# A change to a kernel

A Trainium2 kernel in raw Bass. Each change is traced through the code before it is run; then its result is given, and at the end why.

## The inputs

The reference program's inputs, by name, type and shape:

~~~text
x: float32 [32, 128, 128]
ctx_1024: float32 [32, 120, 128]
fside_BxSxS2_0: float32 [32, 128, 120]
mask_1x1xSxS2_bk0: bool [1, 1, 128, 120]
mask_BxS2_bf0: bool [32, 120]
g_xattn: float32 [2]
g_ffn: float32 [2]
L0_xattn_w_q: float32 [128, 128]
L0_xattn_w_k: float32 [128, 128]
L0_xattn_w_v: float32 [128, 128]
L0_xattn_w_o: float32 [128, 128]
L0_ffn_gate_w: float32 [64, 128]
L0_ffn_gate_b: float32 [64]
L0_ffn_w1: float32 [64, 88, 128]
L0_ffn_w2: float32 [64, 128, 88]
L0_ffn_w3: float32 [64, 88, 128]
L0_ffn_ws1: float32 [176, 128]
L0_ffn_ws2: float32 [128, 176]
L0_ffn_ws3: float32 [176, 128]
L1_xattn_in_proj_weight: float32 [384, 128]
L1_xattn_in_proj_bias: float32 [384]
L1_xattn_out_w: float32 [128, 128]
L1_xattn_out_b: float32 [128]
L1_xattn_head_scales: float32 [16]
L1_ffn_Wr: float32 [128, 8]
L1_ffn_W1: float32 [8, 128, 512]
L1_ffn_b1: float32 [8, 512]
L1_ffn_W2: float32 [8, 512, 128]
L1_ffn_b2: float32 [8, 128]
~~~

## The kernel

This version passes the check below. Parts that the changes do not touch are left out, as marked.

~~~python
from contextlib import ExitStack
import concourse.bass as bass
from concourse import mybir
F32 = mybir.dt.float32
BF16 = mybir.dt.bfloat16
F32R = mybir.dt.float32r
U32 = mybir.dt.uint32
I32 = mybir.dt.int32
U8 = mybir.dt.uint8
ALU = mybir.AluOpType
ACT = mybir.ActivationFunctionType
AX = mybir.AxisListType
B, S, D = 32, 128, 128
KV = 120
H, DK = 16, 8
G = 4
N = B * S
E0, K0, CAP, I0 = 64, 6, 64, 88
SI = 2 * I0
E1, I1 = 8, 512
K1 = N * 2 // E1
EPS = 1e-5
NEG = -1e9
# ... lines 24 to 30 stand in the diff
PAY1 = D + E1
class Steps:
    def __init__(self, eng, sem, per_batch, b, base=0):
        self.eng, self.sem, self.per_batch, self.b, self.k, self.base = eng, sem, per_batch, b, 0, base
    def then(self, instruction, apart=False):
        self.k += 1
        instruction.then_inc(self.sem, 1)
        value = self.b * self.per_batch + self.k + self.base
        if apart:
            Apart.wait(self.eng, self.sem, value)
        else:
            self.eng.wait_ge(self.sem, value)
    def note(self, instruction):
        self.k += 1
        instruction.then_inc(self.sem, 1)
    def settle(self, apart=False):
        value = self.b * self.per_batch + self.k + self.base
        if apart:
            Apart.wait(self.eng, self.sem, value)
        else:
            self.eng.wait_ge(self.sem, value)
    def end(self):
        assert self.k == self.per_batch, (self.k, self.per_batch)
class Chain(Steps):
# ... lines 55 to 58 left out
    def end(self):
        Chain.made = self.k
class Apart:
    set_up = None
    @classmethod
    def wait(cls, eng, event, value):
        if not isinstance(value, int) or value > 0:
            if not isinstance(value, int):
                eng.lower_val(value)
            eng.wait_ge(cls.set_up, 1)
# ... lines 69 to 86 stand in the diff
    return tile[:, bass.ds(b, 1), :].rearrange("p o d -> p (o d)")
def row(dram, b):
    if isinstance(b, int):
        return dram[b]
    return dram[bass.ds(b, 1)].rearrange("o p d -> (o p) d")
def at_col(tile, b):
    if isinstance(b, int):
# ... lines 94 to 98 left out
    return x.rearrange("p (r j d) -> p r j d", r=G, j=G)
def setup_block(nc, t, d, sem, ps):
    loaded, gates = (sem(x) for x in ("weights_loaded", "gates_ready"))
    t.ctx_loaded = sem("ctx_loaded_0")
# ... lines 103 to 109 stand in the diff
        (t.gateT, d.gateT),
    ]
    t.later = later = [
# ... lines 113 to 117 left out
    def tokens(q):
        return t.X[:, 4 * q:4 * q + 4, :], d.x[4 * q:4 * q + 4].rearrange("b p d -> p b d")
    with nc.Block() as block:
        @block.sync
        def _(sp):
# ... lines 123 to 127 left out
            sp.sem_inc(Apart.set_up, 1)
            sp.wait_ge(loaded, n_first)
        @block.tensor
        def _(pe):
            pe.wait_ge(perm_made, 1)
            nc.tensor.matmul(ps[0][:, 0:2], t.perm[:], t.qkvb[:, 0:2], start=True, stop=True).then_inc(permuted, 1)
        @block.gpsimd
        def _(pool):
            c = Steps(pool, consts, 0, 0)
            select = lambda out, op, fill, base, pattern, cm: c.then(nc.gpsimd.affine_select(
                out=out, in_=out, compare_op=op, fill=fill, base=base, pattern=pattern, channel_multiplier=cm))
# ... lines 139 to 147 stand in the diff
                c.then(nc.gpsimd.memset(t.headcols[:, i, i * DK:(i + 1) * DK], 1.0))
            c.then(nc.gpsimd.memset(t.minus_half[:], -0.5))
            nc.gpsimd.iota(t.iota_s[:], pattern=[[1, K1]], base=0, channel_multiplier=0).then_inc(numbered, 1)
            c.then(nc.gpsimd.memset(t.zeros[:], 0.0))
            t.consts_made = c.k
# ... lines 153 to 163 left out
        def _(dve):
            c = Chain(dve)
            c.then(nc.vector.memset(t.Vb[:], 0.0))
            dve.wait_ge(loaded, n_first)
            c.then(nc.vector.tensor_scalar(t.mask0[:], t.mask_u8[:], NEG, -NEG, ALU.mult, ALU.add))
# ... lines 169 to 175 stand in the diff
            dve.wait_ge(permuted, 1)
            c.then(nc.vector.tensor_copy(t.qkb[:], ps[0][:, 0:2]))
            c.then(nc.vector.tensor_scalar(t.qbs[:], t.qkb[:, 0:1], -DK ** -0.5, None, ALU.mult))
            dve.wait_ge(gates, 1)
            c.end()
def attention_block(nc, L, t, d, sem_, ps):
    def sem(name):
        return sem_(f"{name}_{L}")
    ev = Named()
    ev.ctx_loaded = t.ctx_loaded if L == 0 else sem("ctx_loaded")
    ev.rows_stored = sem("rows_stored")
    ev.stats1 = sem("stats1")
    ev.xn = sem("xn")
    ev.xT = sem("xT")
# ... lines 190 to 196 stand in the diff
    ev.mins = sem("mins")
    ev.exped = sem("exped")
    ev.turned = sem("turned")
    ev.pt_dve = sem("pt_dve")
    ev.pt_act = sem("pt_act")
    ev.pv = sem("pv")
    ev.out = sem("out")
    ev.proj = sem("proj")
    ev.resid = sem("resid")
    ev.stats2 = sem("stats2")
    ev.xn2 = sem("xn2")
    ev.xT2 = sem("xT2")
    ev.xT2c = sem("xT2c")
    ev.logits = sem("logits")
    ev.negmax = sem("negmax")
    ev.rexp = sem("rexp")
    ev.payload = sem("payload")
    ev.v0, ev.v1, ev.v4, ev.p1, ev.p2 = t.chains
    base = (lambda per_batch0: 0) if L == 0 else (lambda per_batch0: B * per_batch0)
    if L == 0:
        ev.shares = sem("shares")
        ev.v5 = sem("choice_chain")
        ev.xkept = sem("xkept")
        ev.sel = sem("sel")
        ev.sel_kept = sem("sel_kept")
        ev.cleared = sem("choices_cleared")
    else:
        ev.rstd1 = sem("rstd1")
        ev.bias_loaded = sem("bias_loaded")
        ev.bias_parts = sem("bias_parts")
        ev.p0 = sem("p0")
        ev.p3 = sem("p3")
        ev.y_loaded = sem("expert_rows_loaded")
        ev.ysum = sem("ysum")
        ev.y_used = sem("y_used")
        ev.outb = sem("outb")
        ev.sums_cleared = sem("sums_cleared")
    wq, wk, wv, wo = t.wqT[L], t.wkT[L], t.wvT[L], t.woT[L]
    sc_w = E0 if L == 0 else E1
    M, PV, TB, SC = ps[0], ps[1], ps[2:4], ps[4:8]
    xT_ps, xT2_ps = M[:, 0:S], M[:, S:2 * S]
    q_ps, k_ps, v_ps = M[:, 0:S], M[:, S:S + KV], M[0:KV, S + KV:S + KV + D]
# ... lines 239 to 243 left out
    def used(eng, event, value):
        if not isinstance(value, int) or value > 0:
            eng.wait_ge(event, value)
    def heads(bank):
        return bank[:, 0:G * KV].rearrange("p (j k) -> p j k", j=G)
    with nc.Block() as block:
        @block.sync
        def _(sp):
            def load(b, u):
                Apart.wait(sp, ev.ctx_loaded, b * 16)
# ... lines 254 to 257 left out
            def load_bias(b, u):
                Apart.wait(sp, ev.bias_loaded, b * 16)
                used(sp, ev.bias_parts, b - 1)
                sp.dma_start(t.fb[:, u, :], row(d.fside, b)).then_inc(ev.bias_loaded, 16)
            def clear_sums(b):
                sp.dma_start(row(d.sums, b).rearrange("p (x c) -> p x c", x=2),
                             t.zeros[:, 0:4 * D].unsqueeze(1).broadcast_to([S, 2, 4 * D])).then_inc(ev.sums_cleared, 16)
            def load_choices(b, u):
                Apart.wait(sp, ev.y_loaded, b * 16)
                used(sp, ev.ysum, b - 1)
                sp.dma_start(t.yrows[:, u, :], row(d.choices, b)).then_inc(ev.y_loaded, 16)
            def store_rows(b, v):
                Apart.wait(sp, ev.payload, b + 1)
                if L == 0:
                    Apart.wait(sp, ev.shares, b + 1)
                    used(sp, ev.rows_stored, 16 * b)
                    sp.dma_start(row(d.rows0, b), t.payload[:, v, 0:PAY0]).then_inc(ev.rows_stored, 16)
                else:
                    used(sp, ev.rows_stored, 16 * b)
                    sp.dma_start(row(d.rows, b), t.payload[:, v, 0:PAY1]).then_inc(ev.rows_stored, 16)
            def step(i, k):
# ... lines 279 to 290 left out
                        sp.dma_start(tile[:], src).then_inc(t.rest_loaded, 16)
                if on(i, 0) is not None:
                    if L == 0:
# ... lines 294 to 302 stand in the diff
        def _(pe):
            def transpose_x(b, u):
                pe.wait_ge(ev.xn, b + 1)
# ... lines 306 to 318 left out
            def biases(b, u, r):
                if L == 1:
                    pe.wait_ge(ev.bias_parts, b + 1)
                used(pe, ev.exped, G * (b - 1) + r + 1)
                parts = [t.mask0[:]] if L == 0 else [t.bp[:, u, x, :] for x in range(2)]
                for x, part in enumerate(parts):
# ... lines 325 to 339 stand in the diff
                    used(pe, ev.pt_act, 2 * (b - 1) + r + 1)
                else:
                    pe.wait_ge(ev.pt_dve, 2 * b + r - 1)
                for j in range(G):
                    mm = nc.tensor.transpose(TB[r % 2][0:KV, S * j:S * j + S], t.P[:, r, j, :], t.ident[:])
                mm.then_inc(ev.turned, 1)
            def values(b, v, r):
# ... lines 347 to 350 left out
                if r == 0:
                    used(pe, ev.resid, b)
                    Apart.wait(pe, ev.v_kept, b + 1)
                for out, col in ((pv_ps, None), (sum_ps, t.headcols)):
                    for j in range(G):
                        w = t.Vb[0:KV, v, j, 32 * r:32 * r + 32] if col is None else col[0:KV, r, :]
                        mm = nc.tensor.matmul(out[32 * j:32 * j + 32, :], w,
                                              t.PT[0:KV, r, S * j:S * j + S], start=(r == 0 and col is None),
                                              stop=(r == G - 1), skip_group_check=True)
                mm.then_inc(ev.pv, 1)
            def project_out(b, u):
                pe.wait_ge(ev.out, b + 1)
                if L == 0 and isinstance(b, int) and b == BIAS_AT:
                    pe.wait_ge(t.constants, t.consts_made + t.value_bias_made)
                    nc.tensor.matmul(bias_ps, t.wq_in[1][:], t.woT[1][:], start=True, stop=True)
                nc.tensor.matmul(o_ps, t.oT[:, u, :], wo[:], start=True, stop=True).then_inc(ev.proj, 1)
            def step(i, k):
                u, w = k % 2, (k + 1) % 2
                here, before, after = on(i, 0), on(i, -1), on(i, 1)
# ... lines 370 to 398 left out
                if here is not None:
                    turn(here, 2)
                if after is not None:
                    biases(after, w, 2)
                if before is not None:
                    project_out(before, w)
# ... lines 405 to 423 stand in the diff
                    v_ps.rearrange("p (j r d) -> p j r d", j=G, r=G), ACT.Copy).then_inc(ev.v_kept, 1)
            def on_logits(b):
                return b - 5 if not isinstance(b, int) or b >= 5 else None
            def exponentials(b, r):
                act.wait_ge(ev.mins, G * b + r + 1)
                used(act, ev.turned, G * (b - 1) + r + 1)
                for j in range(G):
                    e = nc.scalar.activation(t.P[:, r, j, :], heads(SC[r])[:, j, :], ACT.Exp,
                                             bias=t.mx[:, G * r + j:G * r + j + 1], scale=-1.0)
                e.then_inc(ev.exped, 1)
            def keep_turned(b, r):
                if L == 0:
                    act.wait_ge(ev.turned, G * b + r + 1)
                    used(act, ev.pv, G * (b - 1) + r + 1)
                    nc.scalar.activation(t.PT[0:KV, r, :], TB[r % 2][0:KV, :], ACT.Copy).then_inc(ev.pt_act, 1)
                else:
                    Apart.wait(act, ev.turned, G * b + r + 1)
                    Apart.wait(act, ev.pv, G * (b - 1) + r + 1)
# ... lines 442 to 459 left out
            def step(i, k):
                u, w = k % 2, (k + 1) % 2
                here = on(i, 0)
# ... lines 463 to 471 left out
                if here is not None:
                    exponentials(here, 2)
                    exponentials(here, 3)
                    keep_turned(here, 2)
                if on(i, -3) is not None:
                    act.wait_ge(ev.xT2, on(i, -3) + 1)
                if on(i, 2) is not None:
# ... lines 479 to 485 stand in the diff
                Apart.wait(pool, stats, b + 1)
                queries0 = L == 0 and k == 0
                c = Steps(pool, stepsem, 4 if queries0 else 1 if k == 0 else 3, b, base(4 if k == 0 else 3))
                c.then(nc.gpsimd.tensor_scalar(t.rs[:, k, u, :], t.mv[:, k, u, 1:2], EPS, None, ALU.add))
                power = nc.gpsimd.tensor_tensor(t.rstd[:, k, u, :], t.rs[:, k, u, :], t.minus_half[:], ALU.pow)
                if queries0:
                    c.then(power)
                    power = nc.gpsimd.tensor_tensor(t.rstd[:, k, u, :], t.rstd[:, k, u, :], t.rowany[:], ALU.mult)
# ... lines 494 to 498 left out
                if k == 0:
                    Apart.wait(pool, ev.xT, b - 1)
                    normed, made = t.xn[:, u, :], ev.xn
                else:
                    Apart.wait(pool, ev.rows_stored, 16 * (b - 3))
                    normed, made = t.payload[:, v, 0:D], ev.xn2
                c.then(nc.gpsimd.tensor_tensor(normed, at(t.X, b), t.mv[:, k, u, 0:1].broadcast_to([128, D]), ALU.subtract))
                nc.gpsimd.tensor_tensor(normed, normed, t.rstd[:, k, u, :].broadcast_to([128, D]), ALU.mult).then_inc(made, 1)
                c.end()
            def split_bias(m, u):
                Apart.wait(pool, ev.bias_loaded, 16 * (m + 1))
                Apart.wait(pool, ev.scores, G * (m - 1))
                c = Steps(pool, ev.p0, 2, m)
                c.then(nc.gpsimd.tensor_tensor(t.fb2[:, 0, :], at(t.padfar_rows, m), t.fb[:, u, :], ALU.subtract),
                       apart=True)
                c.then(nc.gpsimd.tensor_copy(t.bp[:, u, 0, :], t.fb2[:, 0, :]))
# ... lines 515 to 526 stand in the diff
                c = Steps(pool, ev.p3, 2, m)
                half, third = t.yrows[:, u, 0:3 * D], t.yrows[:, u, 3 * D:6 * D]
                c.then(nc.gpsimd.tensor_tensor(half, half, third, ALU.add))
                c.then(nc.gpsimd.tensor_tensor(t.ysum[:, u, :], t.yrows[:, u, 0:D], t.yrows[:, u, D:2 * D], ALU.add))
                nc.gpsimd.tensor_tensor(t.ysum[:, u, :], t.ysum[:, u, :], t.yrows[:, u, 2 * D:3 * D],
                                        ALU.add).then_inc(ev.ysum, 1)
                c.end()
            def add_out_bias(n):
                Apart.wait(pool, ev.xn, n + 1)
                nc.gpsimd.tensor_tensor(at(t.X, n), at(t.X, n), t.outbg[:], ALU.add).then_inc(ev.outb, 1)
            def keep_choice(p, u, v):
                pool.wait_ge(ev.sel, p + 1)
                nc.gpsimd.tensor_tensor(t.payload[:, v, D:D + E0], t.ex[:, u, :],
                                        t.exrec[:, u, :].broadcast_to([128, E0]), ALU.mult).then_inc(ev.shares, 1)
                dst = t.selall[:, :, p:p + 1] if isinstance(p, int) else t.selall[:, :, bass.ds(p, 1)]
                nc.gpsimd.tensor_copy(dst.rearrange("p e o -> p (e o)"), t.sel[:, u, :]).then_inc(ev.sel_kept, 1)
            def keep_xT(p, u):
                Apart.wait(pool, ev.xT2c, p + 1)
# ... lines 545 to 547 left out
            def select(out, op, fill, offset, pattern, cm):
                const.then(nc.gpsimd.affine_select(out=out, in_=out, compare_op=op, fill=fill, base=offset,
                                                   pattern=pattern, channel_multiplier=cm))
# ... lines 551 to 608 left out
                    clear_fetched(0)
                elif i == 7:
                    clear_fetched(1)
            def start_step(i, u, w, k):
# ... lines 613 to 625 stand in the diff
                    add_out_bias(on(i, 2))
                if i >= 0:
                    split_bias(on(i, 2), u)
# ... lines 629 to 632 left out
            def step(i, k):
                u, w = k % 2, (k + 1) % 2
                if L == 1 and isinstance(i, int) and i <= 1:
# ... lines 636 to 639 left out
                if L == 1 and on(i, 3) is not None:
                    expert_sum(on(i, 3), w)
                if L == 1 and on(i, 2) is not None:
# ... lines 643 to 660 stand in the diff
            def stats(b, u, k, event, c):
                used(dve, event, b)
                if k == 1 or L == 0:
                    used(dve, ev.xn if k == 0 else ev.xn2, b - 1)
                c.then(ve.bn_stats(t.st[:, k, :], at(t.X, b)), apart=True)
                ve.bn_aggr(t.mv[:, k, u, :], t.st[:, k, :]).then_inc(event, 1)
            def add_experts(m, u):
                Apart.wait(dve, ev.ysum, m + 1)
                ve.scalar_tensor_tensor(at(t.X, m), t.ysum[:, u, :], ffn_gate, at(t.X, m), ALU.mult,
                                        ALU.add).then_inc(ev.y_used, 1)
                Apart.wait(dve, ev.y_used, m + 1)
            def norm1(n, u, c):
# ... lines 673 to 675 left out
                ve.tensor_scalar(t.xn[:, u, :], at(t.X, n), t.mv[:, 0, u, 0:1], t.rstd[:, 0, u, :],
                                 ALU.subtract, ALU.mult).then_inc(ev.xn, 1)
            def head_min(i, r):
                dve.wait_ge(ev.scores, G * i + r + 1)
                ve.tensor_reduce(t.mx[:, G * r:G * r + G], heads(SC[r]), AX.X, ALU.min).then_inc(ev.mins, 1)
            def keep_turned(i, r):
                dve.wait_ge(ev.turned, G * i + r + 1)
                used(dve, ev.pv, G * (i - 1) + r + 1)
                if L == 0:
                    ve.tensor_copy(t.PT[0:KV, r, :], TB[r % 2][0:KV, :]).then_inc(ev.pt_dve, 1)
                else:
                    ve.tensor_scalar(t.PT[0:KV, r, :], TB[r % 2][0:KV, :], at_col(t.kept, i), None,
                                     ALU.mult).then_inc(ev.pt_dve, 1)
# ... lines 689 to 696 left out
            def residual(p, u):
# ... lines 698 to 700 left out
                elif isinstance(p, int) and p == BIAS_AT:
                    dve.wait_ge(t.constants, t.consts_made + t.out_bias_made)
                    ve.scalar_tensor_tensor(t.outbg[:], bias_ps, t.gate[:, 2:3], t.outbg[:], ALU.mult, ALU.add)
                ve.scalar_tensor_tensor(at(t.X, p), o_ps, attn_gate, at(t.X, p), ALU.mult,
                                        ALU.add).then_inc(ev.resid, 1)
            def stats2(p, u, c):
                Apart.wait(dve, ev.resid, p + 1)
                stats(p, u, 1, ev.stats2, c)
            def router_max(p, u):
                dve.wait_ge(ev.logits, p + 1)
                ve.tensor_reduce(t.negmax[:, u, :], lg_ps, AX.X, ALU.max, negate=True).then_inc(ev.negmax, 1)
# ... lines 712 to 719 left out
            def top0(p, c):
                Apart.wait(dve, ev.v4, 2 * p + 2)
                c.note(ve.max(t.top8[:], t.biased[:]))
            def fence0(c):
                c.settle(apart=True)
                c.note(ve.memset(t.top8[:, K0:8], BIG))
            def mark0(p, c):
                c.settle(apart=True)
                c.note(ve.match_replace(t.marked[:], t.top8[:], t.biased[:], BIG))
            def choose0(p, u, c):
                c.settle()
                used(dve, ev.sel_kept, p - 1)
                ve.tensor_tensor(t.sel[:, u, :], t.marked[:], t.biased[:], ALU.not_equal).then_inc(ev.sel, 1)
            def number0(p, u, v, c):
                dve.wait_ge(ev.sel, p + 1)
                ve.tensor_tensor_scan(t.payload[:, v, D + E0:PAY0], t.sel[:, u, :], t.sel[:, u, :], 0.0, ALU.add,
                                      ALU.max).then_inc(ev.payload, 1)
            def router1(p, u, v, c):
                c.settle()
                c.then(ve.tensor_scalar(t.payload[:, v, D:PAY1], t.ex[:, u, 0:E1], t.exrec[:, u, :], None, ALU.mult))
                dst = t.scores1[:, :, p:p + 1] if isinstance(p, int) else t.scores1[:, :, bass.ds(p, 1)]
# ... lines 741 to 747 stand in the diff
                s5 = None if chosen is None else Steps(dve, ev.v5, 3, chosen)
                if here is not None:
                    for r in range(G):
                        head_min(here, r)
                if s5 is not None:
                    top0(chosen, s5)
                if s4 is not None:
                    router_max(routed, u)
# ... lines 756 to 775 left out
                if s4 is not None:
                    router_invert(routed, u, s4)
                if s1 is not None:
                    residual(before, w)
                if s4 is not None:
                    if isinstance(i, int) and i == 4:
                        dve.wait_ge(t.rest_loaded, t.rest_count)
                    biased0(routed, u, k, s4)
                if s1 is not None:
                    stats2(before, w, s1)
# ... lines 786 to 791 stand in the diff
                    return
                u, w = k % 2, (k + 1) % 2
                here, before = on(i, 0), on(i, -1)
                held = isinstance(i, int) and i == -1
                s0 = None if on(i, 3) is None or held else Steps(dve, ev.v0, 1, on(i, 3), base(1))
                s1 = None if before is None else Steps(dve, ev.v1, 2, before, base(2))
                s4 = None if on(i, -4) is None else Steps(dve, ev.v4, 2, on(i, -4), base(2))
                if here is not None:
# ... lines 800 to 823 left out
                if s1 is not None:
                    residual(before, w)
                if s1 is not None:
                    stats2(before, w, s1)
                if s0 is not None and not (isinstance(i, int) and i == 0):
                    norm1(on(i, 3), w, s0)
                if s4 is not None:
                    router1(on(i, -4), u, k, s4)
# ... lines 832 to 838 stand in the diff
    GE = 8
    NG = E0 // GE
    NK = E0 // 2
# ... lines 842 to 857 left out
    CUM = ps[7], ps[5], ps[4], ps[6]
    FIRST = ps[3][:, 0:E0 // 4]
    Z, Y, TP, PICK = ps[4], ps[5], ps[6], ps[7]
    AHEAD = 2
# ... lines 862 to 873 left out
    def free(eng, n):
        if n >= 2:
            eng.wait_ge(*users[n - 2])
    with nc.Block(no_gpsimd_drain=True) as block:
# ... lines 878 to 918 left out
        def _(pe):
            def running_counts(j):
                for q in range(4 * j, 4 * j + 4):
                    mm = nc.tensor.matmul(CUM[j][:, 128 * (q % 4):128 * (q % 4) + 128],
                                          t.selall[:, 4 * q:4 * q + 4, :].rearrange("p e b -> p (e b)"), t.upto[:],
                                          start=True, stop=True)
                mm.then_inc(l_cum, 1)
            def picks(n):
# ... lines 927 to 931 left out
                for h in range(2):
                    q = (k + h) // 2
                    mm = nc.tensor.matmul(PICK[:, 129 * h:129 * h + 129],
                                          t.tile_of[:, q, 2 * h:2 * h + 2, :].rearrange("p e r -> p (e r)"),
                                          t.cumb[:, q, :], start=True, stop=True)
                mm.then_inc(l_pick, 1)
            def hidden(b, c):
# ... lines 939 to 941 left out
                for k, bank in enumerate(pair(n)):
                    mm = nc.tensor.matmul(bank[0:I0, :], t.ws13T[:, (2 * k + c) * I0:(2 * k + c + 1) * I0], rhs,
                                          start=True, stop=True)
                mm.then_inc(s_h, 1)
            def project(b):
# ... lines 947 to 951 left out
                for k in range(T4):
                    for c in range(2):
                        mm = nc.tensor.matmul(Z[:, D * k:D * k + D], t.uT[:, c, S * k:S * k + S],
                                              t.ws2T[:, c, :], start=(c == 0), stop=(c == 1))
                mm.then_inc(s_z, 1)
            def places(g):
# ... lines 958 to 962 left out
                for k in range(4):
                    mm = nc.tensor.transpose(TP[:, 128 * k:128 * k + 128], t.xp[:, 4 * (g % 4) + k, 0:D], t.ident[:])
                mm.then_inc(r_T, 1)
            def expert_hidden(g):
# ... lines 967 to 970 left out
                for e in range(GE):
                    for k, bank in enumerate(pair(n)):
                        mm = nc.tensor.matmul(bank[0:I0, CAP * e:CAP * e + CAP],
                                              t.w13[:, g % 2, e, k * I0:(k + 1) * I0],
                                              t.xpT[:, g % 2, CAP * e:CAP * e + CAP], start=True, stop=True)
                mm.then_inc(r_h, 1)
            def outputs(g):
# ... lines 978 to 981 left out
                for e in range(GE):
                    h = CAP * (e % 2)
                    mm = nc.tensor.matmul(Y[h:h + CAP, D * (e // 2):D * (e // 2) + D],
                                          t.gT[:, g % 2, CAP * e:CAP * e + CAP], t.w2[:, g % 2, e, :],
                                          start=True, stop=True)
                mm.then_inc(r_y, 1)
# ... lines 988 to 1040 left out
        def _(dve):
            ve = nc.vector
            c = Chain(dve)
            def gated(b, half):
# ... lines 1045 to 1048 left out
                ve.tensor_tensor(t.uT[:, half, :], pair(n)[1][0:I0, :], t.silu[:, n % 2, :], ALU.mult).then_inc(s_u, 1)
            def add_shared(b):
                dve.wait_ge(s_z, b + 1)
                rows = t.X[:, T4 * b:T4 * b + T4, :].rearrange("p k d -> p (k d)")
                ve.scalar_tensor_tensor(rows, Z[:, :], t.gate[:, 1:2], rows, ALU.mult, ALU.add).then_inc(s_zadd, 1)
# ... lines 1054 to 1058 left out
            def keep_counts(j):
                ve.tensor_tensor(t.cumb[:, 4 * j:4 * j + 4, 0:128], CUM[j][:].rearrange("p (q s) -> p q s", q=4),
                                 t.tile_first[:, 4 * j:4 * j + 4].unsqueeze(2).broadcast_to([128, 4, 128]),
                                 ALU.add).then_inc(l_cumb, 1)
# ... lines 1063 to 1084 left out
            def tokens(g):
                dve.wait_ge(l_counted, 4 * g + 4)
                ve.tensor_scalar(t.place_tok[:, 4 * g:4 * g + 4], t.place_tokf[:, 4 * g:4 * g + 4], float(2 * N), None,
                                 ALU.add).then_inc(l_tok, 1)
# ... lines 1089 to 1092 left out
            def weights_and_rows(g):
# ... lines 1094 to 1104 left out
                ve.tensor_scalar(t.place_row[:, 4 * g:4 * g + 4], t.place_rowf[:, 4 * g:4 * g + 4],
                                 float(K0 * 2 * N - 1), None, ALU.add).then_inc(l_row, 1)
            def scale(g):
# ... lines 1108 to 1110 left out
                ve.tensor_tensor(t.yo[:, g % 2, :, :], Y[:, :].rearrange("p (k d) -> p k d", k=4),
                                 t.wt[:, 4 * g:4 * g + 4].unsqueeze(2).broadcast_to([128, 4, D]),
                                 ALU.mult).then_inc(r_yo, 1)
# ... lines 1114 to 1133 left out
            for g in range(NG):
# ... lines 1135 to 1141 left out
                ve.tensor_tensor(t.gT[:, g % 2, :], pair(n)[1][0:I0, :], t.silu[:, n % 2, :],
                                 ALU.mult).then_inc(r_u, 1)
# ... lines 1144 to 1156 left out
def choice_block(nc, t, d, sem, ps):
# ... lines 1158 to 1162 left out
    with nc.Block() as block:
        @block.tensor
        def _(pe):
            every_other = t.scores1[:].rearrange("p e k -> p (e k)")
            for h in range(2):
                mm = nc.tensor.transpose(ps[0][:, 128 * h:128 * h + 128], every_other[:, h:256:2], t.ident[:])
            mm.then_inc(turned, 1)
            for h in range(2):
                mm = nc.tensor.transpose(ps[6][:, 128 * h:128 * h + 128],
                                         t.scores1[:, 4 * h:4 * h + 4, :].rearrange("p e k -> p (e k)"), t.ident[:])
            mm.then_inc(turned, 1)
# ... lines 1174 to 1179 left out
            for h in range(2):
                mm = nc.tensor.matmul(ps[5][:, 2 * h:2 * h + 2], t.to_tiles[:, h, :], t.halves[:], start=True, stop=True)
            mm.then_inc(halves_moved, 1)
# ... lines 1183 to 1198 left out
        def _(dve):
# ... lines 1200 to 1216 left out
            def find_bits(k):
                s = Steps(dve, k_v, 8, k)
                for q in range(3):
                    ve.tensor_scalar(t.junk16[:, q, :], t.s16[:], t.cand[:, q:q + 1].bitcast(F32), 0.0,
                                     ALU.is_ge, ALU.add, accum_out=t.cnt_b[:, q:q + 1]).then_inc(k_cnt, 1)
# ... lines 1222 to 1273 left out
def experts1_block(nc, t, d, sem, ps):
# ... lines 1275 to 1279 left out
    ev = Named()
    ev.oh = sem("moe_oh")
    ev.counted = sem("moe_counted")
    ev.picked = sem("moe_picked")
    ev.listed = sem("moe_listed")
    ev.placing = sem("moe_placing")
    ev.gathered = [sem(f"moe_gathered{u}") for u in range(2)]
    ev.placed = [sem(f"moe_placed{u}") for u in range(2)]
    ev.turned = sem("moe_turned")
    ev.turned_copied = sem("moe_turned_copied")
    ev.hidden = sem("moe_hidden")
    ev.gelu = sem("moe_gelu")
    ev.out = sem("moe_out")
    ev.scaled = sem("moe_scaled")
    ev.weights = sem("moe_weights")
    ev.sums = [sem(f"moe_sums_loaded{q}") for q in range(PARTS)]
    ev.summed = sem("moe_summed")
    ev.stored = sem("moe_stored")
    ev.v_y = sem("moe_v_y")
    ev.gate_ready = sem("moe_gate_ready")
    HB, Y, TB = ps[0:4], ps[4:6], ps[6:8]
    def later(eng, event, value):
        if value > 0:
            eng.wait_ge(event, value)
# ... lines 1304 to 1307 left out
    with nc.Block() as block:
        @block.sync
        def _(sp):
# ... lines 1311 to 1333 left out
            for q in range(PARTS):
                sp.wait_ge(ev.summed, PARTS * (E1 - 1) + q + 1)
                sp.dma_start(d.out[BP * q:BP * q + BP].rearrange("b p d -> p b d"),
                             t.X[:, BP * q:BP * q + BP, :]).then_inc(ev.stored, 16)
            sp.wait_ge(ev.stored, 16 * PARTS)
        @block.tensor
        def _(pe):
# ... lines 1341 to 1349 left out
            def turn(e):
                pe.wait_ge(ev.gathered[e % 2], gathers(e))
                pe.wait_ge(ev.counted, NT * (e + 2) if e < 2 else min(NT * (e + 3), NT * E1))
                for s in range(2):
                    for k in range(4):
                        mm = nc.tensor.transpose(TB[s][:, 128 * k:128 * k + 128], t.xg[:, e % 2, 4 * s + k, 0:D],
                                                 t.ident[:])
                    mm.then_inc(ev.turned, 1)
# ... lines 1358 to 1365 left out
            def out(e, s):
                pe.wait_ge(ev.gelu, 8 * e + 4 * s + 4)
                later(pe, ev.scaled, 2 * e + s - 1)
                for k in range(4):
# ... lines 1370 to 1372 left out
                    for c in range(C1):
                        mm = nc.tensor.matmul(Y[s][:, D * k:D * k + D], t.ge[:, s, c, 128 * k:128 * k + 128],
                                              t.w2x[:, e % 2, c, :], start=(c == 0), stop=(c == C1 - 1))
                    if k == 3:
                        mm.then_inc(ev.out, 1)
# ... lines 1378 to 1395 left out
        def _(act):
# ... lines 1397 to 1402 left out
            def gelu(e, s):
                for c in range(C1):
                    act.wait_ge(ev.hidden, 8 * e + 4 * s + c + 1)
                    later(act, ev.out, 2 * e + s - 1)
                    nc.scalar.activation(t.ge[:, s, c, :], HB[c][:, :], ACT.Gelu,
                                         bias=t.b1x[:, e % 2, c:c + 1]).then_inc(ev.gelu, 1)
# ... lines 1409 to 1441 left out
        def _(dve):
# ... lines 1443 to 1451 left out
            def ranges(e, half):
# ... lines 1453 to 1455 left out
                ve.scalar_tensor_tensor(t.oh[:, part], t.slotno[:, part], t.lasts[:, e:e + 1], t.oh[:, part], ALU.is_lt,
                                        ALU.mult).then_inc(ev.oh, 1)
# ... lines 1458 to 1463 left out
            def keep_list(e, half):
# ... lines 1465 to 1467 left out
                ve.tensor_scalar(t.sum_rows[:, e, part], t.tokf[:, e % 2, part], float(E1), float(e), ALU.mult,
                                 ALU.add).then_inc(ev.placing, 1)
            def gates(e):
                dve.wait_ge(ev.gathered[e % 2], gathers(e))
                ve.tensor_scalar(t.gs[:, e % 2, :], t.xg[:, e % 2, :, D + e:D + e + 1].rearrange("p k o -> p (k o)"),
                                 t.gate[:, 3:4], None, ALU.mult).then_inc(ev.gate_ready, 1)
                dve.wait_ge(ev.gate_ready, e + 1)
            def scale(e, s):
# ... lines 1476 to 1483 left out
                ve.tensor_tensor(y, y, t.gs[:, e % 2, 4 * s:4 * s + 4].unsqueeze(2).broadcast_to([128, 4, D]),
                                 ALU.mult).then_inc(ev.scaled, 1)
            def add_sums(e):
                for q in range(PARTS):
# ... lines 1488 to 1490 left out
                    ve.tensor_tensor(t.X[:, part, :], t.X[:, part, :], columns(e)[:, part, :], ALU.add).then_inc(ev.summed, 1)
# ... lines 1492 to 1514 left out
def flamingo_kernel(nc, **dram):
# ... lines 1516 to 1552 left out
    d.rows = nc.dram_tensor("token_rows", [B, S, PAY1], F32, kind="Internal").ap()
    d.rows_flat = d.rows.rearrange("b s w -> (b s) w")
    with ExitStack() as ctx:
        def sem(name):
            return ctx.enter_context(nc.semaphore(name))
        t = Named()
        Apart.set_up = sem("set_up")
        Chain.steps, Chain.made = sem("vector_chain"), 0
        t.chains = [sem(f"{x}_chain") for x in ("stats1", "normalise", "router", "rstd1", "rstd2")]
        def tile(where, name, shape, dt, partitions=128):
            return where.enter_context(nc.sbuf_tensor(name, [partitions] + shape, dt))
        t.X = tile(ctx, "X", [B, D], F32)
# ... lines 1565 to 1578 left out
        ps = [ctx.enter_context(nc.psum_tensor(f"bank{k}", [128, 512], F32)) for k in range(8)]
        with ExitStack() as ex0:
# ... lines 1581 to 1609 left out
            t.place_rowf = tile(ex0, "place_rowf", [E0 // 2], F32)
            t.place_row = tile(ex0, "place_row", [E0 // 2], U32)
            t.ctx = tile(ex0, "ctx", [2, KV], F32)
# ... lines 1613 to 1622 stand in the diff
            t.kept = tile(ex0, "kept", [B], F32, KV)
            t.headcols = tile(ex0, "headcols", [G, 32], F32)
            t.Vb = tile(ex0, "Vb", [4, G, 160], F32)
            t.xn = tile(ex0, "xn", [2, D], F32)
# ... lines 1627 to 1730 left out
def laid_out(i):
# ... lines 1732 to 1735 left out
    qb, kb, vb = inb.reshape(3, D)
# ... lines 1737 to 1774 left out
~~~

## The check

Each version is built for the chip and then run in the instruction-level simulator with its race detector on. The run must end, and the outputs must be finite and agree with the reference within bounds. A version can fail by a data race, a semaphore race, a deadlock, NaN or inf, wrong values, a read of memory that it has not written, or a refusal by the build. The simulator fills memory that was never written with NaN and refuses most reads of bytes that still belong to an earlier tile.

## Change 1, to the kernel above

~~~diff
--- before.py
+++ after.py
@@ -24,7 +24,7 @@
 FAR = -1e30
 BIG = 3.0e38
 UNROLL = 4
-AHEAD, BEHIND = 4, (5, 4)
+AHEAD, BEHIND = 4, 4
 LOOP_FROM, LOOP_TO = 8, 28
 BIAS_AT = 6
 PAY0 = D + 2 * E0
@@ -69,18 +69,20 @@
             eng.wait_ge(event, value)
 class Named:
     pass
-def pipelined(eng, step, L):
+def pipelined(eng, step):
     for i in range(-AHEAD, LOOP_FROM):
         step(i, i % UNROLL)
     with eng.Fori(LOOP_FROM, LOOP_TO - UNROLL + 1, UNROLL) as i:
         for k in range(UNROLL):
             step(i + k, k)
-    for i in range(LOOP_TO, B + BEHIND[L]):
+    for i in range(LOOP_TO, B + BEHIND):
         step(i, i % UNROLL)
 def on(i, offset):
     if isinstance(i, int):
         return i + offset if 0 <= i + offset < B else None
     return i + offset
+def draining(i, ahead=0):
+    return isinstance(i, int) and i >= B + 1 - ahead
 def at(tile, b):
     if isinstance(b, int):
         return tile[:, b, :]
@@ -103,7 +105,7 @@
     consts = t.constants = sem("constants_step")
     t.tokens_loaded, t.rest_loaded = sem("tokens_loaded"), sem("rest_loaded")
     numbered, slots_made = sem("slots_numbered"), sem("slot_numbers_made")
-    consts_made, perm_made, permuted = (sem(x) for x in ("query_masks_made", "order_made", "biases_ordered"))
+    consts_made, perm_made, permuted = (sem(x) for x in ("key_masks_made", "order_made", "biases_ordered"))
     first = [
         (t.graw, d.graw.partition_broadcast(128)), (t.mask_u8, d.mask0),
         (t.wq_in[0], d.wqT0), (t.wk_in[0], d.wkT0), (t.qkvb, d.qkvb), (t.wvT[0], d.wvT0), (t.woT[0], d.woT0),
@@ -139,9 +141,9 @@
             for tile in (t.ident, t.identb):
                 c.then(nc.gpsimd.memset(tile[:], 0.0))
                 select(tile[:], ALU.not_equal, 1.0, 0, [[-1, 128]], 1)
-            c.then(nc.gpsimd.memset(t.qmask4[:], 1.0))
-            select(t.qmask4[:], ALU.is_ge, 0.0, 0, [[-DK, G], [-32, G]], 1)
-            nc.gpsimd.affine_select(out=t.qmask4[:], in_=t.qmask4[:], compare_op=ALU.is_ge, fill=0.0, base=DK - 1,
+            c.then(nc.gpsimd.memset(t.kmask4[:], 1.0))
+            select(t.kmask4[:], ALU.is_ge, 0.0, 0, [[-DK, G], [-32, G]], 1)
+            nc.gpsimd.affine_select(out=t.kmask4[:], in_=t.kmask4[:], compare_op=ALU.is_ge, fill=0.0, base=DK - 1,
                                     pattern=[[DK, G], [32, G]], channel_multiplier=-1).then_inc(consts_made, 1)
             c.then(nc.gpsimd.memset(t.headcols[:], 0.0))
             for i in range(G):
@@ -169,7 +171,7 @@
             c.then(nc.vector.tensor_copy(t.mask_f[:], t.mask_u8[:]))
             c.then(nc.vector.tensor_reduce(t.rowany[:], t.mask_f[:], AX.X, ALU.max))
             dve.wait_ge(consts_made, 1)
-            c.then(nc.vector.tensor_reduce(t.qmask[:], t.qmask4[:], AX.X, ALU.add))
+            c.then(nc.vector.tensor_reduce(t.kmask[:], t.kmask4[:], AX.X, ALU.add))
             c.then(nc.vector.tensor_copy(grouped(t.wqT[0][:]), by_group(t.wq_in[0][:])))
             c.then(nc.vector.tensor_copy(grouped(t.wkT[0][:]), by_group(t.wk_in[0][:])))
             nc.vector.tensor_copy(grouped(t.perm[:]), by_group(t.ident[:])).then_inc(perm_made, 1)
@@ -190,7 +192,7 @@
     ev.xTc = sem("xTc")
     ev.qkv = sem("qkv")
     ev.q_kept = sem("q_kept")
-    ev.q_heads = sem("q_heads")
+    ev.k_heads = sem("k_heads")
     ev.k_kept = sem("k_kept")
     ev.v_kept = sem("v_kept")
     ev.scores = sem("scores")
@@ -294,9 +296,11 @@
                         clear_choices(on(i, 0))
                     else:
                         clear_sums(on(i, 0))
-                if on(i, -5 if L == 0 else -4) is not None:
-                    store_rows(on(i, -5 if L == 0 else -4), (k + 3) % 4 if L == 0 else k)
-            pipelined(sp, step, L)
+                if L == 0 and not draining(i) and on(i, -5) is not None:
+                    store_rows(on(i, -5), (k + 3) % 4)
+                if (L == 1 or draining(i, 1)) and on(i, -4) is not None:
+                    store_rows(on(i, -4), k)
+            pipelined(sp, step)
             sp.wait_ge(ev.rows_stored, 16 * B)
             sp.wait_ge(ev.cleared if L == 0 else ev.sums_cleared, 16 * B)
         @block.tensor
@@ -325,15 +329,12 @@
                     nc.tensor.matmul(heads(SC[r]), t.identb[:] if L == 0 else t.identr[:], part.unsqueeze(1).broadcast_to([S, G, KV]),
                                      start=(x == 0), stop=False)
             def scores(b, u):
-                Apart.wait(pe, ev.q_heads, b + 1)
-                Apart.wait(pe, ev.k_kept, b + 1)
-                for j in range(G):
-                    for r in range(G):
-                        rows = slice(32 * r, 32 * r + 32)
-                        mm = nc.tensor.matmul(heads(SC[r])[:, j, :], t.Qm[rows, u, j, :], t.Kf[rows, u, :],
-                                              start=False, stop=(j == G - 1))
-                        if j == G - 1:
-                            mm.then_inc(ev.scores, 1)
+                Apart.wait(pe, ev.q_kept, b + 1)
+                Apart.wait(pe, ev.k_heads, b + 1)
+                for r in range(G):
+                    rows = slice(32 * r, 32 * r + 32)
+                    nc.tensor.matmul(heads(SC[r]), t.qf[rows, u, :], t.Km[rows, u, :, :],
+                                     start=False, stop=True).then_inc(ev.scores, 1)
             def turn(b, r):
                 pe.wait_ge(ev.exped, G * b + r + 1)
                 if r < 2:
@@ -405,19 +406,19 @@
                 if after is not None:
                     biases(after, w, 3)
                     scores(after, w)
-            pipelined(pe, step, L)
+            pipelined(pe, step)
         @block.scalar
         def _(act):
             def keep_projections(b, u, v):
                 act.wait_ge(ev.qkv, b + 1)
                 if on_logits(b) is not None:
                     act.wait_ge(ev.negmax, on_logits(b) + 1)
-                used(act, ev.q_heads, b - 1)
+                used(act, ev.k_heads, b - 1)
                 used(act, ev.scores, G * (b - 1))
                 qb, kb = (0.0, 0.0) if L == 0 else (t.qbs[:], t.qkb[:, 1:2])
+                nc.scalar.activation(t.Kf[:, u, :], k_ps, ACT.Identity, bias=kb).then_inc(ev.k_kept, 1)
                 nc.scalar.activation(t.qf[:, u, :], q_ps, ACT.Identity, bias=qb,
                                      scale=-DK ** -0.5).then_inc(ev.q_kept, 1)
-                nc.scalar.activation(t.Kf[:, u, :], k_ps, ACT.Identity, bias=kb).then_inc(ev.k_kept, 1)
                 used(act, ev.pv, G * (b - 3))
                 nc.scalar.activation(
                     t.Vb[0:KV, v, :, :].rearrange("p j (r x) -> p j r x", x=40)[:, :, :, 0:DK],
@@ -479,7 +480,7 @@
                     copy_x(on(i, 2), u)
                 if on(i, -3) is not None:
                     copy_x2(on(i, -3), w)
-            pipelined(act, step, L)
+            pipelined(act, step)
         @block.gpsimd
         def _(pool):
             def rstd(b, u, k, stats, stepsem, v=None):
@@ -515,12 +516,12 @@
                 nc.gpsimd.tensor_tensor(t.bp[:, u, 1, :], t.fb2[:, 0, :], t.bp[:, u, 0, :],
                                         ALU.subtract).then_inc(ev.bias_parts, 1)
                 c.end()
-            def head_queries(n, w):
-                pool.wait_ge(ev.q_kept, n + 1)
+            def head_keys(n, w):
+                pool.wait_ge(ev.k_kept, n + 1)
                 used(pool, ev.scores, G * (n - 1))
-                nc.gpsimd.tensor_tensor(t.Qm[:, w, :, :], t.qf[:, w, :].unsqueeze(1).broadcast_to([D, G, S]),
-                                        t.qmask[:].unsqueeze(2).broadcast_to([D, G, S]),
-                                        ALU.mult).then_inc(ev.q_heads, 1)
+                nc.gpsimd.tensor_tensor(t.Km[:, w, :, :], t.Kf[:, w, :].unsqueeze(1).broadcast_to([D, G, KV]),
+                                        t.kmask[:].unsqueeze(2).broadcast_to([D, G, KV]),
+                                        ALU.mult).then_inc(ev.k_heads, 1)
             def expert_sum(m, u):
                 Apart.wait(pool, ev.y_loaded, 16 * (m + 1))
                 Apart.wait(pool, ev.y_used, m - 1)
@@ -613,13 +614,13 @@
                 if i == -3:
                     split_bias(0, 0)
                 if i == -1:
-                    head_queries(0, 0)
+                    head_keys(0, 0)
                     split_bias(1, 1)
                 if i == 0:
-                    head_queries(1, 1)
+                    head_keys(1, 1)
                     rstd(2, 0, 0, ev.stats1, ev.p1)
                 if i == 1:
-                    head_queries(2, 0)
+                    head_keys(2, 0)
                 if on(i, 3) is not None:
                     expert_sum(on(i, 3), w)
                 if on(i, 2) is not None:
@@ -643,18 +644,20 @@
                     add_out_bias(on(i, 2))
                     split_bias(on(i, 2), u)
                 if on(i, 1) is not None:
-                    head_queries(on(i, 1), w)
+                    head_keys(on(i, 1), w)
                 if on(i, 3) is not None:
                     rstd(on(i, 3), w, 0, ev.stats1, ev.p1)
-                if L == 0 and on(i, -2) is not None:
+                if L == 0 and not draining(i) and on(i, -2) is not None:
                     rstd(on(i, -2), u, 1, ev.stats2, ev.p2, (k + 2) % 4)
-                if L == 1 and on(i, -1) is not None:
+                if (L == 1 or draining(i, 1)) and on(i, -1) is not None:
                     rstd(on(i, -1), w, 1, ev.stats2, ev.p2, (k + 3) % 4)
-                if L == 0 and on(i, -5) is not None:
+                if L == 0 and not draining(i) and on(i, -5) is not None:
                     keep_choice(on(i, -5), w, (k + 3) % 4)
+                if draining(i, 1) and L == 0 and on(i, -4) is not None:
+                    keep_choice(on(i, -4), u, k)
                 if L == 0 and isinstance(i, int):
                     for_later(i)
-            pipelined(pool, step, L)
+            pipelined(pool, step)
         @block.vector
         def _(dve):
             ve = nc.vector
@@ -741,7 +744,7 @@
                 ve.tensor_copy(dst.rearrange("p e o -> p (e o)"), t.payload[:, v, D:PAY1]).then_inc(ev.payload, 1)
             def first_step(i, k):
                 u, w = k % 2, (k + 1) % 2
-                here, before, routed, chosen = on(i, 0), on(i, -1), on(i, -4), on(i, -5)
+                here, before, routed, chosen = on(i, 0), on(i, -1), on(i, -4), None if draining(i) else on(i, -5)
                 s0 = None if on(i, 3) is None else Steps(dve, ev.v0, 1, on(i, 3), base(1))
                 s1 = None if before is None else Steps(dve, ev.v1, 2, before, base(2))
                 s4 = None if routed is None else Steps(dve, ev.v4, 2, routed, base(2))
@@ -786,6 +789,14 @@
                 for c in (s0, s1, s4, s5):
                     if c is not None:
                         c.end()
+                if draining(i, 1) and routed is not None:
+                    now = Steps(dve, ev.v5, 3, routed)
+                    top0(routed, now)
+                    fence0(now)
+                    mark0(routed, now)
+                    choose0(routed, u, now)
+                    number0(routed, u, k, now)
+                    now.end()
             def step(i, k):
                 if L == 0:
                     first_step(i, k)
@@ -832,7 +843,7 @@
                 for c in (s0, s1, s4):
                     if c is not None:
                         c.end()
-            pipelined(dve, step, L)
+            pipelined(dve, step)
 def experts0_block(nc, t, d, sem, ps):
     T4 = 4
     NB = B // T4
@@ -1613,10 +1624,10 @@
             t.fb = tile(ex0, "fb", [2, KV], F32)
             t.fb2 = tile(ex0, "fb2", [1, KV], F32)
             t.bp = tile(ex0, "bp", [2, 2, KV], F32R)
-            t.Qm = tile(ex0, "Qm", [2, G, S], F32)
+            t.Km = tile(ex0, "Km", [2, G, KV], F32)
             t.Kf = tile(ex0, "Kf", [2, KV], F32)
-            t.qmask4 = tile(ex0, "qmask4", [G, G], F32)
-            t.qmask = tile(ex0, "qmask", [G], F32)
+            t.kmask4 = tile(ex0, "kmask4", [G, G], F32)
+            t.kmask = tile(ex0, "kmask", [G], F32)
             t.qbs = tile(ex0, "qbs", [1], F32)
             t.qkb = tile(ex0, "qkb", [2], F32)
             t.qf = tile(ex0, "qf", [2, S], F32)
~~~

### Trace

1. The diff, hunk by hunk.
- `BEHIND` becomes 4 for both layers, and `pipelined` loses `L`. Layer 0 now ends at step 35 instead of 36. `draining(i, ahead)` is new.
- Setup: `qmask4`/`qmask` become `kmask4`/`kmask`, and the event `q_heads` becomes `k_heads`.
- SP: layer 0 stores batch i-5 until draining and batch i-4 from `draining(i, 1)`.
- PE `scores`: four matmuls of 480 columns into `SC[r]` (banks 4 to 7), reading `t.qf` and `t.Km`.
- ACT: `Kf` is written before `qf`, with the guard on `k_heads`.
- Pool: `head_keys` writes `Km`. The second `rstd` and `keep_choice` get drain branches.
- DVE: `chosen` is None while draining, and a tail block does the choice for `routed`.
- Tiles: `Km` replaces `Qm`; `kmask4` and `kmask` replace the query masks.

2. Score arithmetic. Before, head j of group r used `t.Qm[rows, u, j, :]` against `t.Kf[rows, u, :]`. Now `t.qf[rows, u, :]` meets `t.Km[rows, u, :, :]`, with the mask on the other factor. The mask is 0 or 1 per contraction row, so each product is unchanged. The output `heads(SC[r])` is [128, 4, 120], 480 fp32 = 1920 bytes, inside a 2048-byte bank. `biases` opened the same columns with `start=(x == 0)`, so `start=False` adds. The four row groups go to four different banks, so no two row tiles write one bank. `ev.scores` still rises by 4 per batch, in r order.

3. Are the new score operands guarded? `scores` waits `q_kept` and `k_heads` at b+1. `head_keys` waits `k_kept` at n+1, so `Kf` is written before it is read.
Overwrites, at b = 10 in slot 0: ACT waits `used(act, ev.scores, G * (b - 1))` = 36, meaning batches 0 to 8 are scored, so `qf` of batch 8 is free. It also waits `used(act, ev.k_heads, b - 1)` = 9, so `Kf` of batch 8 has been read. Pool waits scores 36 before it rewrites `Km` slot 0. All three slots are covered by those lines.

4. Shapes and space. `Km` is 2·4·120·4 = 3840 bytes against 4096 for `Qm`, so space shrinks. The Pool multiply has [128, 4, 120] on every operand, all in SBUF. `kmask` is reduced by DVE after `consts_made`, in the setup block as before. ACT reads k, then q, then v from bank 0, with `v_kept` still last. The PE's waits before it reuses that bank stand in left-out lines.

5. Drain arithmetic, B = 32. `draining(i)` holds from i = 33 and `draining(i, 1)` from i = 32. For a loop index that is not an int both are False.
- SP at i = 32 stores 27 into slot (0+3)%4 = 3, then 28 from slot 0. Steps 33, 34 and 35 store 29, 30 and 31. That makes 32 stores.
- Pool's second `rstd`: i = 32 does 30 (slot 2, u 0) and then 31 (slot 3, w 1). At i = 33, `on(33, -1)` is None. All 32 are made.
- `keep_choice`: i = 32 does 27 and then 28, then 29, 30 and 31.
- DVE: i = 32 chooses 27 in the ordinary part and 28 in the tail, then 29 to 31. `Steps(dve, ev.v5, 3, ...)` keeps counting by batch.
Every batch appears once with its own slot, so the totals agree.

6. Does moving batch 31's `rstd` a step earlier respect the four payload slots? The second norm waits `Apart.wait(pool, ev.rows_stored, 16 * (b - 3))`, and `Apart.wait` ends in `eng.wait_ge(event, value)`, so it blocks the Pool stream.
First trip: b = 0 gives a negative value, no wait. Middle trip, i = 20: `rstd(18, ...)` waits 16·15 = 240, stores 0 to 14. Store 14 is issued at SP step 19 and needs `keep_choice(14)`, Pool step 19. Both come earlier, so it proceeds.
i = 32, first call: `rstd(30)` waits 16·27 = 432, stores 0 to 26. Store 26 is at SP step 31 with `keep_choice(26)` at Pool step 31. This proceeds too.
i = 32, second call: `rstd(31)` waits 16·28 = 448, so store 27 must have completed. This is real slot reuse, since 31 % 4 = 27 % 4 = 3.

7. Who lets store 27 go? SP at i = 32 runs `store_rows(27, 3)`, which does `Apart.wait(sp, ev.payload, b + 1)` = 28 and, for layer 0, `Apart.wait(sp, ev.shares, b + 1)` = 28. The printed increment of `shares` is in `keep_choice`, one per batch. By the end of Pool step 31 batches 0 to 26 are done, so `shares` = 27. The 28th comes from `keep_choice(27)`, which in Pool step 32 stands below both `rstd` lines:
`if (L == 1 or draining(i, 1)) and on(i, -1) is not None: rstd(...)` first, then `if L == 0 and not draining(i) and on(i, -5) is not None: keep_choice(...)`.
Pool therefore waits for rows_stored 448, SP waits for shares 28, and the increment of shares is behind Pool's own wait. The Trainium skill gives GpSimd a strict FIFO queue, and a wait in its stream holds back what follows, so `keep_choice(27)` cannot overtake. The cycle is closed.

8. Could another line break the cycle? `rows_stored` is raised only by SP's stores in the printed code. Stores 0 to 26 give 432, and 28 comes after 27 in SP's stream. DVE can finish `number0(27)` and so raise payload to 28, but that satisfies only the first of SP's two waits. Layer 1 runs the same early `rstd(i-1)`, yet its stores sit at i-4 and do not wait on `shares`. At i = 20 it waits 16·16 = 256, that is up to store 15, made at step 19. Layer 1 has no such cycle.

9. DVE's tail, briefly. At i = 32 `choose0(28)` waits `sel_kept` 27, which batches 0 to 26 provide. `choose0(29)` at i = 33 needs 28, which is also held behind Pool's blocked step. It is a consequence of the same stop.

10. Weighing. The key-mask rewrite is sound in values, guards and space. The drain counts are right, but the order inside Pool step 32 makes `rstd(31)` wait for a store that depends on a later Pool instruction. This depends on no timing and occurs on every schedule in layer 0. The forecast is a hang near the end of the first attention block.

Verdict before the run: it deadlocks (chance of passing: 3 in 100).

### Result

The version deadlocked.

~~~text
DeadlockException: Deadlock detected!
simulate(): machine quiescent with 13 timeline(s) still parked — deadlock:
  Core 0: PL waits for SP, SP waits for PL.
  The program has branches, so an instruction said to be still to come may never run.
  Core 0: PL is stuck at I-3634 (TensorTensor, kernel.py:506): rows_stored_0 (Sem118) is 432 and must be >= 448. SP I-409 (DMACopy, kernel.py:276) would add 16, but comes 1 instruction after I-408, where SP is stuck; 4 more instructions would add to it.
  Core 0: SP is stuck at I-408 (EventSemaphore, just before kernel.py:276): shares_0 (Sem146) is 27 and must be >= 28. PL I-3638 (TensorTensor, kernel.py:540) would add 1, but comes 2 instructions after I-3634, where P
~~~

## Trying a fix

Steps 6 and 7 found this cycle: Pool, at I-3634, has `rows_stored_0` at 432 against 448; SP, at I-408, has `shares_0` at 27 against 28. The cut message places the missing `shares` increment, I-3638, behind Pool's wait. The repair must put `keep_choice(27)` before `rstd(31)`.

~~~diff
--- before.py
+++ after.py
@@ -650,8 +650,8 @@
                 if L == 0 and not draining(i) and on(i, -2) is not None:
                     rstd(on(i, -2), u, 1, ev.stats2, ev.p2, (k + 2) % 4)
+                if L == 0 and not draining(i) and on(i, -5) is not None:
+                    keep_choice(on(i, -5), w, (k + 3) % 4)
                 if (L == 1 or draining(i, 1)) and on(i, -1) is not None:
                     rstd(on(i, -1), w, 1, ev.stats2, ev.p2, (k + 3) % 4)
-                if L == 0 and not draining(i) and on(i, -5) is not None:
-                    keep_choice(on(i, -5), w, (k + 3) % 4)
                 if draining(i, 1) and L == 0 and on(i, -4) is not None:
                     keep_choice(on(i, -4), u, k)
~~~

Pool step 32 now runs `rstd(30)`, `keep_choice(27)`, `rstd(31)`, `keep_choice(28)`. `shares` reaches 28 before the wait for 448, and `number0(27)` raises `payload` without needing `rstd(31)`. Counts, slots and layer 1's order stay the same, and no space is added. The remaining risk is a fault in the last drain steps, or in left-out lines, that the hang hid; it seems small. Chance of passing: 87 in 100.

The patched version passed the check.

The run confirms that the patched version completes and meets the check; it was not run on a chip. The patch cures the fault and keeps the whole change. The first two instructions of `rstd(31)`, which stand above its `rows_stored` wait, now follow `keep_choice(27)` and its wait on `ev.sel`. By the code, returning `rstd(31)` to step 33 would also break this cycle (not run), but it would give up that early norm.

## Why change 1 failed

The rule comes from the code and the message: a wait holds back the later instructions of its stream, so an increment behind it cannot satisfy it.

In the first kernel layer 0 had only the -2 offset, so `rstd(31)` fell in step 33, after step 32's `keep_choice(27)`. A chip running these streams would hang on the same semaphores (not run).

The trace in hindsight. The forecast was right. Steps 6 and 7 decided it, and both hold. Step 8's search for another incrementer agrees with the message, which names one SP store and counts four more; by the code these are stores 28 to 31. The patched version settles step 9's held `choose0(29)`, as a consequence that goes with the cycle. The end of step 4 leaves the PE's bank 0 waits to left-out lines, and the verdict did not use them. One wording is wrong: step 5 says that SP stores 27 "into slot" 3, but payload slot 3 is the source of that DMA (`sp.dma_start(row(d.rows0, b), t.payload[:, v, 0:PAY0])`); its counts stand. Step 8's "SP's two waits" leaves out `used(sp, ev.rows_stored, 16 * b)` in `store_rows(27, 3)`; it asks for 432, which is already met, so the cycle stands.

To carry over. When a drain step pulls a later batch's work forward on one engine, list that engine's instructions of the step in order. For each new or moved wait, follow the awaited event through the other engines and check that no increment it needs stands below the wait in the same stream.
